# Separate completion semaphores for the two Gram-matrix stores, and a new order of work in the last block

A Trainium2 kernel in raw Bass, reviewed for correctness before it was run.

## The reference

~~~python
import numpy as np
import jax
import jax.numpy as jnp
def _softmax(x, axis=-1):
    return jax.nn.softmax(x, axis=axis)
def _gelu(x):
    return jax.nn.gelu(x, approximate=True)
def _silu(x):
    return jax.nn.silu(x)
def _sigmoid(x):
    return jax.nn.sigmoid(x)
def _layernorm(x, axis=-1, eps=1e-05):
    m = jnp.mean(x, axis=axis, keepdims=True)
    v = jnp.var(x, axis=axis, keepdims=True)
    return (x - m) / jnp.sqrt(v + eps)
def _scatter_add(tgt, idx, src, axis=0):
    return tgt.at[idx].add(src)
def _segment_sum(src, seg, n):
    return jax.ops.segment_sum(src, seg, n)
kernel_name = 'mk_dlrm_tower_d1_rec_r8_6264ca'
def setup_inputs(seed: int=0):
    np.random.seed(seed)
    _w = jnp.asarray
    def _rec_inputs():
        import jax
        import jax.numpy as jnp
        _tk = jax.random.key(seed)
        dense_ctx = jax.random.normal(jax.random.fold_in(_tk, 190), (2048, 16), jnp.float32)
        ids = jnp.stack([jax.random.randint(jax.random.fold_in(_tk, 200 + f), (2048,), 0, v, jnp.int32) for f, v in enumerate([12500, 1250, 1250, 12500, 12500, 1250, 1250, 1000, 1000, 12500, 125000, 1250, 12500, 12500, 12500, 12500, 1000, 1000, 1000, 1000, 1250, 1000, 1000, 1250, 1000, 1250, 1000])], axis=1)
        tbl_0 = 0.05 * jax.random.normal(jax.random.fold_in(_tk, 500 + 0), (12500, 128), jnp.float32)
        tbl_1 = 0.05 * jax.random.normal(jax.random.fold_in(_tk, 500 + 1), (1250, 128), jnp.float32)
        tbl_2 = 0.05 * jax.random.normal(jax.random.fold_in(_tk, 500 + 2), (1250, 128), jnp.float32)
        tbl_3 = 0.05 * jax.random.normal(jax.random.fold_in(_tk, 500 + 3), (12500, 128), jnp.float32)
        tbl_4 = 0.05 * jax.random.normal(jax.random.fold_in(_tk, 500 + 4), (12500, 128), jnp.float32)
        tbl_5 = 0.05 * jax.random.normal(jax.random.fold_in(_tk, 500 + 5), (1250, 128), jnp.float32)
        tbl_6 = 0.05 * jax.random.normal(jax.random.fold_in(_tk, 500 + 6), (1250, 128), jnp.float32)
        tbl_7 = 0.05 * jax.random.normal(jax.random.fold_in(_tk, 500 + 7), (1000, 128), jnp.float32)
        tbl_8 = 0.05 * jax.random.normal(jax.random.fold_in(_tk, 500 + 8), (1000, 128), jnp.float32)
        tbl_9 = 0.05 * jax.random.normal(jax.random.fold_in(_tk, 500 + 9), (12500, 128), jnp.float32)
        tbl_10 = 0.05 * jax.random.normal(jax.random.fold_in(_tk, 500 + 10), (125000, 128), jnp.float32)
        tbl_11 = 0.05 * jax.random.normal(jax.random.fold_in(_tk, 500 + 11), (1250, 128), jnp.float32)
        tbl_12 = 0.05 * jax.random.normal(jax.random.fold_in(_tk, 500 + 12), (12500, 128), jnp.float32)
        tbl_13 = 0.05 * jax.random.normal(jax.random.fold_in(_tk, 500 + 13), (12500, 128), jnp.float32)
        tbl_14 = 0.05 * jax.random.normal(jax.random.fold_in(_tk, 500 + 14), (12500, 128), jnp.float32)
        tbl_15 = 0.05 * jax.random.normal(jax.random.fold_in(_tk, 500 + 15), (12500, 128), jnp.float32)
        tbl_16 = 0.05 * jax.random.normal(jax.random.fold_in(_tk, 500 + 16), (1000, 128), jnp.float32)
        tbl_17 = 0.05 * jax.random.normal(jax.random.fold_in(_tk, 500 + 17), (1000, 128), jnp.float32)
        tbl_18 = 0.05 * jax.random.normal(jax.random.fold_in(_tk, 500 + 18), (1000, 128), jnp.float32)
        tbl_19 = 0.05 * jax.random.normal(jax.random.fold_in(_tk, 500 + 19), (1000, 128), jnp.float32)
        tbl_20 = 0.05 * jax.random.normal(jax.random.fold_in(_tk, 500 + 20), (1250, 128), jnp.float32)
        tbl_21 = 0.05 * jax.random.normal(jax.random.fold_in(_tk, 500 + 21), (1000, 128), jnp.float32)
        tbl_22 = 0.05 * jax.random.normal(jax.random.fold_in(_tk, 500 + 22), (1000, 128), jnp.float32)
        tbl_23 = 0.05 * jax.random.normal(jax.random.fold_in(_tk, 500 + 23), (1250, 128), jnp.float32)
        tbl_24 = 0.05 * jax.random.normal(jax.random.fold_in(_tk, 500 + 24), (1000, 128), jnp.float32)
        tbl_25 = 0.05 * jax.random.normal(jax.random.fold_in(_tk, 500 + 25), (1250, 128), jnp.float32)
        tbl_26 = 0.05 * jax.random.normal(jax.random.fold_in(_tk, 500 + 26), (1000, 128), jnp.float32)
        _rk = jax.random.fold_in(_tk, 7)
        W_top1 = 0.0521996 * jax.random.normal(jax.random.fold_in(_tk, 801), (367, 512), jnp.float32)
        W_top2 = 0.0441942 * jax.random.normal(jax.random.fold_in(_tk, 802), (512, 256), jnp.float32)
        W_top3 = 0.0625 * jax.random.normal(jax.random.fold_in(_tk, 803), (256, 1), jnp.float32)
        b_top1 = jnp.zeros((512,), jnp.float32)
        b_top2 = jnp.zeros((256,), jnp.float32)
        return (dense_ctx, ids, tbl_0, tbl_1, tbl_2, tbl_3, tbl_4, tbl_5, tbl_6, tbl_7, tbl_8, tbl_9, tbl_10, tbl_11, tbl_12, tbl_13, tbl_14, tbl_15, tbl_16, tbl_17, tbl_18, tbl_19, tbl_20, tbl_21, tbl_22, tbl_23, tbl_24, tbl_25, tbl_26, W_top1, b_top1, W_top2, b_top2, W_top3)
    dense_ctx, ids, tbl_0, tbl_1, tbl_2, tbl_3, tbl_4, tbl_5, tbl_6, tbl_7, tbl_8, tbl_9, tbl_10, tbl_11, tbl_12, tbl_13, tbl_14, tbl_15, tbl_16, tbl_17, tbl_18, tbl_19, tbl_20, tbl_21, tbl_22, tbl_23, tbl_24, tbl_25, tbl_26, W_top1, b_top1, W_top2, b_top2, W_top3 = _rec_inputs()
    def _L0_rec_setup():
        import jax, jax.numpy as jnp
        import numpy as np
        B, F, D = (2048, 27, 128)
        _TRIL_I, _TRIL_J = np.tril_indices(F, k=-1)
        key = jax.random.key(seed)
        features = jax.random.normal(key, (B, F, D), dtype=jnp.float32)
        return {'features': features}
    _L0_rec_all = _L0_rec_setup()
    _L0_rec_in = {k: v for k, v in _L0_rec_all.items() if k in ()}
    del _L0_rec_all
    return {'dense_ctx': dense_ctx, 'ids': ids, 'tbl_0': tbl_0, 'tbl_1': tbl_1, 'tbl_2': tbl_2, 'tbl_3': tbl_3, 'tbl_4': tbl_4, 'tbl_5': tbl_5, 'tbl_6': tbl_6, 'tbl_7': tbl_7, 'tbl_8': tbl_8, 'tbl_9': tbl_9, 'tbl_10': tbl_10, 'tbl_11': tbl_11, 'tbl_12': tbl_12, 'tbl_13': tbl_13, 'tbl_14': tbl_14, 'tbl_15': tbl_15, 'tbl_16': tbl_16, 'tbl_17': tbl_17, 'tbl_18': tbl_18, 'tbl_19': tbl_19, 'tbl_20': tbl_20, 'tbl_21': tbl_21, 'tbl_22': tbl_22, 'tbl_23': tbl_23, 'tbl_24': tbl_24, 'tbl_25': tbl_25, 'tbl_26': tbl_26, 'W_top1': W_top1, 'b_top1': b_top1, 'W_top2': W_top2, 'b_top2': b_top2, 'W_top3': W_top3}
def reference(dense_ctx, ids, tbl_0, tbl_1, tbl_2, tbl_3, tbl_4, tbl_5, tbl_6, tbl_7, tbl_8, tbl_9, tbl_10, tbl_11, tbl_12, tbl_13, tbl_14, tbl_15, tbl_16, tbl_17, tbl_18, tbl_19, tbl_20, tbl_21, tbl_22, tbl_23, tbl_24, tbl_25, tbl_26, W_top1, b_top1, W_top2, b_top2, W_top3):
    import jax
    import jax.numpy as jnp
    def _L0_rec_ref(features):
        import jax, jax.numpy as jnp
        import numpy as np
        B, F, D = (2048, 27, 128)
        _TRIL_I, _TRIL_J = np.tril_indices(F, k=-1)
        xactions = jnp.einsum('bfd,bgd->bfg', features, features)
        activations = xactions[:, _TRIL_I, _TRIL_J]
        return activations
    e = jnp.stack([tbl_0[ids[:, 0]], tbl_1[ids[:, 1]], tbl_2[ids[:, 2]], tbl_3[ids[:, 3]], tbl_4[ids[:, 4]], tbl_5[ids[:, 5]], tbl_6[ids[:, 6]], tbl_7[ids[:, 7]], tbl_8[ids[:, 8]], tbl_9[ids[:, 9]], tbl_10[ids[:, 10]], tbl_11[ids[:, 11]], tbl_12[ids[:, 12]], tbl_13[ids[:, 13]], tbl_14[ids[:, 14]], tbl_15[ids[:, 15]], tbl_16[ids[:, 16]], tbl_17[ids[:, 17]], tbl_18[ids[:, 18]], tbl_19[ids[:, 19]], tbl_20[ids[:, 20]], tbl_21[ids[:, 21]], tbl_22[ids[:, 22]], tbl_23[ids[:, 23]], tbl_24[ids[:, 24]], tbl_25[ids[:, 25]], tbl_26[ids[:, 26]]], axis=1)
    z = _L0_rec_ref(e)
    z = z.reshape(z.shape[0], -1)
    h = jnp.concatenate([z, dense_ctx], axis=1)
    h = jnp.maximum(h @ W_top1 + b_top1, 0.0)
    h = jnp.maximum(h @ W_top2 + b_top2, 0.0)
    y = h @ W_top3
    return y
_drawn_inputs = setup_inputs
def setup_inputs(seed=0):
    import zlib
    import numpy as np
    out = dict(_drawn_inputs(seed))
    spreads = {'b_top1': (0.0, 0.1), 'b_top2': (0.0, 0.1)}
    factors = {}
    for name, (base, spread) in spreads.items():
        noise = np.random.default_rng([zlib.crc32(name.encode()), seed]).standard_normal(out[name].shape)
        drawn = base * np.exp(spread * noise) if base else spread * noise
        out[name] = jnp.asarray(drawn.astype(out[name].dtype))
    for name, factor in factors.items():
        out[name] = (out[name] * factor).astype(out[name].dtype)
    return out
~~~

## The kernel before

This version passed the check below.

~~~python
import concourse.bass as bass
from concourse import mybir
from contextlib import ExitStack
VOCAB = [12500, 1250, 1250, 12500, 12500, 1250, 1250, 1000, 1000, 12500, 125000, 1250, 12500, 12500,
         12500, 12500, 1000, 1000, 1000, 1000, 1250, 1000, 1000, 1250, 1000, 1250, 1000]
F = len(VOCAB)
D = 128
SAMPLES = 2048
DENSE = 16
H1, H2 = 512, 256
P = 128
BLOCK = 256
BLOCKS = SAMPLES // BLOCK
HALVES = BLOCK // P
CHUNKS = 8
PICKED = [f for f in range(F) if VOCAB[f] == 1000][:9]
GATHERED = [f for f in range(F) if f not in PICKED]
ROWS = 1000 // CHUNKS
PLACES = GATHERED + PICKED
NG, NP = len(GATHERED), len(PICKED)
ROWS_T = F + NP
GROUP = 3
GROUPS = NG // GROUP
TBANKS = HALVES * GROUPS
PBANKS = (NP + 1) // 2
ONEHOTS = 4
QUADS = 4
SPAN = BLOCK // QUADS
HSPAN = P // QUADS
FILL = 16
GBANKS = BLOCK // (QUADS * FILL)
RING = (F - 1) // 2
WRAPPED = F + RING
ZCHUNKS = 3
AROWS = F // ZCHUNKS
ZROWS = AROWS * RING
DROWS = [0, 5, 11]
DFROM = [0, 0, 5]
N1, N2 = H1 // P, H2 // P
def pair_rows():
    rows = []
    for c in range(ZCHUNKS):
        for k in range(1, RING + 1):
            for a in range(c * AROWS, (c + 1) * AROWS):
                i, j = PLACES[a], PLACES[(a + k) % F]
                i, j = max(i, j), min(i, j)
                rows.append(i * (i - 1) // 2 + j)
    return rows
def row_of(place, p):
    return NP + place if p else F - 1 - place
def dlrm_tower(nc, ids_g, ids_p, tables, dense_t, w1_pairs, w1_dense, b1, w2, b2, w3, out):
    f32, f32r = mybir.dt.float32, mybir.dt.float32r
    i32, f16 = mybir.dt.int32, mybir.dt.float16
    ALU = mybir.AluOpType
    ACT = mybir.ActivationFunctionType
    ctx = ExitStack()
    with ctx:
        def sb(name, shape, dt):
            return ctx.enter_context(nc.sbuf_tensor(name, shape, dt))
        def pb(name):
            return ctx.enter_context(nc.psum_tensor(name, [P, 512], f32))
        def sem(name):
            return ctx.enter_context(nc.semaphore(name))
        idx = sb("idx", [P, 2, HALVES, NG], i32)
        emb = sb("emb", [P, 2, HALVES, NG, D], f32)
        emb_t = sb("emb_t", [P, ROWS_T, BLOCK], f32)
        parts = sb("parts", [ROWS, NP, 2, CHUNKS, D], f32r)
        ids_wide = sb("ids_wide", [ROWS, 2, 2 * BLOCK], i32)
        ids_half = sb("ids_half", [ROWS, 2, 2 * BLOCK], f16)
        row_int = sb("row_int", [P, CHUNKS], i32)
        row_no = sb("row_no", [P, CHUNKS], f32)
        onehot = sb("onehot", [ROWS, ONEHOTS, 2 * BLOCK], f32r)
        ident = sb("ident", [P, P], f32)
        gram = sb("gram", [P, F, SPAN], f32)
        z = sb("z", [P, ZCHUNKS, BLOCK], f32)
        z_parts = sb("z_parts", [P, 2, ZCHUNKS, BLOCK], f32r)
        w1_parts = sb("w1_parts", [P, 2, ZCHUNKS, H1], f32r)
        w2_parts = sb("w2_parts", [P, 2, N1, H2], f32r)
        w3_sb = sb("w3_sb", [P, N2], f32)
        b1_sb = sb("b1_sb", [P, N1], f32)
        b2_sb = sb("b2_sb", [P, N2], f32)
        hid = sb("hid", [P, 2, BLOCK], f32)
        hid1_parts = sb("hid1_parts", [P, 2, N1, BLOCK], f32r)
        y_sb = sb("y_sb", [P, BLOCKS, HALVES], f32)
        stage = emb_t[0:ROWS, NP:F].rearrange("p f s -> p (f s)")
        STAGES = (F - NP) * BLOCK // (CHUNKS * D)
        w1_stage = emb_t[:, F:ROWS_T].rearrange("p f s -> p (f s)")
        w2_stage = gram[:].rearrange("p f s -> p (f s)")
        gram_dram = nc.dram_tensor("gram_dram", (2, QUADS, 32, WRAPPED, SPAN), f32, kind="Internal").ap()
        p_turn = [pb(f"p_turn{i}") for i in range(2)]
        p_pick = [pb(f"p_pick{i}") for i in range(2)]
        p_gram = [pb(f"p_gram{i}") for i in range(2)]
        p_mlp = [pb(f"p_mlp{i}") for i in range(2)]
        table_in = [sem(f"table_in{i}") for i in range(STAGES)]
        weights_in = sem("weights_in")
        idx_in = [[sem(f"idx_in{p}{h}") for h in range(HALVES)] for p in range(2)]
        wide_in = [sem(f"wide_in{i}") for i in range(2)]
        gathers_begun = sem("gathers_begun")
        gathered = [[[sem(f"gathered{p}{h}{g}") for g in range(GROUPS)] for h in range(HALVES)]
                    for p in range(2)]
        z_in = [sem(f"z_in{c}") for c in range(ZCHUNKS)]
        z_in_last = sem("z_in_last")
        ident_zeroed = sem("ident_zeroed")
        ident_made = sem("ident_made")
        rows_counted = sem("rows_counted")
        rows_known = sem("rows_known")
        gram_zeroed = sem("gram_zeroed")
        table_high = sem("table_high")
        table_split = sem("table_split")
        weight_high = sem("weight_high")
        weight_split = sem("weight_split")
        ids_halved = sem("ids_halved")
        onehot_made = sem("onehot_made")
        onehot_used = sem("onehot_used")
        picked_copied = sem("picked_copied")
        turned = sem("turned")
        turned_copied = sem("turned_copied")
        odd_copied = sem("odd_copied")
        gram_done = sem("gram_done")
        gram_copied = sem("gram_copied")
        gram_stored = sem("gram_stored")
        z_high = sem("z_high")
        z_split = sem("z_split")
        sum1_done = sem("sum1_done")
        hid1_out = sem("hid1_out")
        hid1_high = sem("hid1_high")
        hid1_split = sem("hid1_split")
        sum2_done = sem("sum2_done")
        hid2_out = sem("hid2_out")
        y_done = sem("y_done")
        y_copied = sem("y_copied")
        y_stored = sem("y_stored")
        WEIGHT_LOADS = ZCHUNKS + 2 + 4
        WEIGHT_PIECES = ZCHUNKS + 1
        Z_LOADS = [QUADS + (d > 0) for d in DROWS]
        ZK = [ZROWS + d for d in DROWS]
        AHEAD = 3
        LAST = BLOCKS - 1
        turn_banks = p_turn + p_pick
        sum1_banks = p_mlp + p_pick
        def before(b, p, u):
            return b - 1, 1 - p, (u + p - 1)
        def after(b, p, u):
            return b + 1, 1 - p, (u + p)
        def embeddings(p, place, n, sample, samples):
            step = row_of(1, p) - row_of(0, p)
            return bass.AP(emb_t, row_of(place, p) * BLOCK + sample,
                           [[ROWS_T * BLOCK, P], [step * BLOCK, n]] + ([[1, samples]] if samples > 1 else []))
        def is_(b, n):
            return isinstance(b, int) and b == n
        def blocks(eng, step):
            step(0, 0, 0)
            with eng.Fori(0, BLOCKS // 2 - 1) as i:
                step(i * 2 + 1, 1, i)
                step(i * 2 + 2, 0, i + 1)
            step(BLOCKS - 1, 1, BLOCKS // 2 - 1)
        early, late = range(0, ONEHOTS), range(ONEHOTS, CHUNKS)
        def tables_of(w):
            return range(2 * w, min(2 * w + 2, NP))
        GROUP_PAIRS = [range(g, g + 2) for g in range(0, GROUPS, 2)]
        def load_pairs(eng, p, c, loaded):
            for q in range(QUADS):
                a = c * AROWS
                at = a if p else F - 1 - a
                step = WRAPPED if p else -WRAPPED
                pairs = bass.AP(gram_dram.tensor, (((p * QUADS + q) * 32 + at) * WRAPPED + a + 1) * SPAN,
                                [[SPAN, RING], [(step + 1) * SPAN, AROWS], [1, SPAN]])
                eng.dma_start(z[0:ZROWS, c, q * SPAN:(q + 1) * SPAN], pairs).then_inc(loaded, 16)
        block = ctx.enter_context(nc.Block())
        @block.sync
        def _(sp):
            def load_idx(b, p, h):
                sp.dma_start(idx[:, p, h], ids_g[bass.ds(b, 1), h].rearrange("o p g -> (o p) g"))\
                    .then_inc(idx_in[p][h], 16)
            def load_wide(b, p, w):
                n = len(tables_of(w))
                sp.dma_start(ids_wide[:, (p + w) % 2, 0:n * BLOCK],
                             ids_p[bass.ds(b, 1), 2 * w:2 * w + n].rearrange("o n s -> o (n s)")
                             .broadcast_to([ROWS, n * BLOCK])).then_inc(wide_in[(p + w) % 2], 16)
            def load_table(n):
                if n >= STAGES:
                    sp.wait_ge(table_split, n - STAGES + 1)
                sp.dma_start(stage[:, n % STAGES * CHUNKS * D:(n % STAGES + 1) * CHUNKS * D],
                             tables[PICKED[n]].rearrange("(p c) d -> p (c d)", c=CHUNKS))\
                    .then_inc(table_in[n % STAGES], 16)
            load_idx(0, 0, 0)
            load_idx(0, 0, 1)
            load_idx(1, 1, 0)
            for w in range(PBANKS):
                if w < PBANKS - 1:
                    if w >= 2:
                        sp.wait_ge(ids_halved, w - 1)
                    load_wide(0, 0, w)
                for n in tables_of(w):
                    load_table(n)
            for c in range(ZCHUNKS):
                sp.dma_start(w1_stage[0:ZROWS, c * H1:(c + 1) * H1], w1_pairs[c * ZROWS:(c + 1) * ZROWS, :])\
                    .then_inc(weights_in, 16)
                if DROWS[c]:
                    sp.dma_start(w1_stage[ZROWS:ZK[c], c * H1:(c + 1) * H1],
                                 w1_dense[DFROM[c]:DFROM[c] + DROWS[c], :]).then_inc(weights_in, 16)
            sp.dma_start(w2_stage[:, 0:N1 * H2].rearrange("p (k n) -> p k n", k=N1),
                         w2.rearrange("(k p) n -> p k n", p=P)).then_inc(weights_in, 16)
            with nc.allow_non_contiguous_dma(reason="small vectors, one value per partition"):
                sp.dma_start(w3_sb[:], w3.rearrange("(k p) o -> p (k o)", p=P)).then_inc(weights_in, 16)
                sp.dma_start(b1_sb[:], b1.rearrange("(k p) -> p k", p=P)).then_inc(weights_in, 16)
                sp.dma_start(b2_sb[:], b2.rearrange("(k p) -> p k", p=P)).then_inc(weights_in, 16)
            sp.wait_ge(ids_halved, PBANKS - 2)
            load_wide(0, 0, PBANKS - 1)
            for w in range(2):
                sp.wait_ge(ids_halved, PBANKS + w - 1)
                load_wide(1, 1, w)
            def load_z(b, p):
                sp.wait_ge(gram_stored, (b + 1) * 32)
                for c in range(ZCHUNKS):
                    load_pairs(sp, p, c, z_in[c])
                    if DROWS[c]:
                        load_dense(b, c)
            def load_dense(b, c):
                sp.dma_start(z[ZROWS:ZK[c], c],
                             dense_t[DFROM[c]:DFROM[c] + DROWS[c], bass.ds(b, 1), :]
                             .rearrange("d o s -> d (o s)")).then_inc(z_in[c], 16)
            def wide_ahead(b, p, w):
                sp.wait_ge(ids_halved, (b + 1) * PBANKS + (w - 1))
                if w < PBANKS:
                    load_wide(b + 1, 1 - p, w)
                else:
                    load_wide(b + 2, p, w - PBANKS)
            def step(b, p, u):
                more, has_old = not is_(b, BLOCKS - 1), not is_(b, 0)
                if more:
                    if has_old:
                        sp.wait_ge(turned, b * TBANKS)
                    load_idx(b + 1, 1 - p, 1)
                    wide_ahead(b, p, 2)
                if has_old:
                    old, old_p, _ = before(b, p, u)
                    load_z(old, old_p)
                if more:
                    wide_ahead(b, p, 3)
                    sp.wait_ge(turned, b * TBANKS + GROUPS)
                    load_idx(b + 2, p, 0)
                    for w in range(4, PBANKS + 2):
                        wide_ahead(b, p, w)
                sp.wait_ge(gram_copied, (b + 1) * GBANKS)
                rows = gram_dram[p].rearrange("q a b s -> (q a) b s")
                sp.dma_start(rows[:, 0:F], gram[:]).then_inc(gram_stored, 16)
                sp.dma_start(rows[:, F:WRAPPED], gram[:, 0:RING]).then_inc(gram_stored, 16)
            blocks(sp, step)
            sp.wait_ge(z_split, (BLOCKS - 1) * ZCHUNKS)
            for c in range(ZCHUNKS):
                if DROWS[c]:
                    load_dense(LAST, c)
            sp.wait_ge(gram_stored, BLOCKS * 32)
            for c in range(ZCHUNKS - 1):
                load_pairs(sp, 1, c, z_in[c])
            sp.wait_ge(idx_in[0][0], 16 * (BLOCKS // 2 + 1))
            for w in range(2):
                sp.wait_ge(wide_in[w], 16 * (BLOCKS * PBANKS // 2 + 1))
            sp.wait_ge(y_copied, BLOCKS + 1)
            sp.dma_start(out, y_sb[:].rearrange("p b h -> p (b h)")).then_inc(y_stored, 16)
            sp.wait_ge(y_stored, 16)
        @block.gpsimd
        def _(pool):
            pool.iota(row_int[:], pattern=[[1, CHUNKS]], base=0, channel_multiplier=CHUNKS)\
                .then_inc(rows_counted, 1)
            pool.memset(ident[:], 0.0).then_inc(ident_zeroed, 1)
            pool.wait_ge(ident_zeroed, 1)
            pool.affine_select(out=ident[:], in_=ident[:], compare_op=ALU.not_equal, fill=1.0, base=0,
                               pattern=[[-1, P]], channel_multiplier=1).then_inc(ident_made, 1)
            def step(b, p, u):
                for h in range(HALVES):
                    pool.wait_ge(idx_in[p][h], (u + 1) * 16)
                    pool.sem_inc(gathers_begun, 1)
                    for g in range(NG):
                        pool.indirect_dma_start(
                            emb[:, p, h, g], None, tables[GATHERED[g]],
                            bass.IndirectOffsetOnAxis(idx[:, p, h, g:g + 1], 0),
                        ).then_inc(gathered[p][h][g // GROUP], 16)
            blocks(pool, step)
            pool.wait_ge(z_split, LAST * ZCHUNKS)
            pool.wait_ge(gram_stored, BLOCKS * 32)
            load_pairs(pool, 1, ZCHUNKS - 1, z_in_last)
        @block.tensor
        def _(pe):
            def turn(b, p, u, h, groups):
                for g in groups:
                    r = h * GROUPS + g
                    pe.wait_ge(gathered[p][h][g], (u + 1) * (16 * GROUP))
                    if is_(b, LAST) and h == 1:
                        if g < 2:
                            pe.wait_ge(turned_copied, LAST * TBANKS + (r - 1))
                        elif g < 4:
                            pe.wait_ge(picked_copied, BLOCKS * PBANKS)
                        elif g % 2 == 0:
                            pe.wait_ge(turned_copied, LAST * TBANKS + GROUPS + (g - 4) // 2 + 1)
                        else:
                            pe.wait_ge(odd_copied, (g - 4) // 2 + 1)
                        bank = turn_banks[g % 4]
                    else:
                        if not (is_(b, 0) and r < 2):
                            pe.wait_ge(turned_copied, b * TBANKS + (r - 1))
                        bank = p_turn[r % 2]
                    for k in range(GROUP):
                        last = pe.transpose(bank[:, k * P:(k + 1) * P],
                                            emb[:, p, h, g * GROUP + k], ident[:])
                    last.then_inc(turned, 1)
            def grams(b, p, h, quarters):
                if is_(b, LAST) and h == 1:
                    pe.wait_ge(turned_copied, LAST * TBANKS + GROUPS + GROUPS // 2)
                    pe.wait_ge(odd_copied, GROUPS // 2)
                else:
                    pe.wait_ge(turned_copied, b * TBANKS + (h + 1) * GROUPS)
                if h == 0:
                    pe.wait_ge(picked_copied, (b + 1) * PBANKS)
                for part in quarters:
                    v = h * (HSPAN // FILL) + part
                    if not (is_(b, 0) and v < 2):
                        pe.wait_ge(gram_copied, b * GBANKS + (v - 1))
                    for k in range(FILL):
                        for q in range(QUADS):
                            s = h * P + q * HSPAN + part * FILL + k
                            e = emb_t[:, 0 if p == 0 else NP:F if p == 0 else ROWS_T, s]
                            last = pe.matmul(p_gram[v % 2][32 * q:32 * q + F, k * F:(k + 1) * F],
                                             e, e, start=True, stop=True)
                    last.then_inc(gram_done, 1)
            def pick(b, p, u, w, chunks=range(CHUNKS)):
                if is_(b, 0):
                    pe.wait_ge(table_split, tables_of(w)[-1] + 1)
                if chunks[0] == 0 and not (is_(b, 0) and w < 2):
                    pe.wait_ge(picked_copied, b * PBANKS + (w - 1))
                for c in chunks:
                    pe.wait_ge(onehot_made, b * (CHUNKS * PBANKS) + (CHUNKS * w + c + 1))
                    for n in tables_of(w):
                        cols = slice(n % 2 * BLOCK, (n % 2 + 1) * BLOCK)
                        for part in range(2):
                            last = pe.matmul(p_pick[(p + w) % 2][:, cols], parts[:, n, part, c],
                                             onehot[:, c % ONEHOTS, cols],
                                             start=c == 0 and part == 0 and n % 2 == 0,
                                             stop=c == CHUNKS - 1 and part == 1, skip_group_check=True)
                    last.then_inc(onehot_used, 1)
            def product1(bank, n, c):
                for wp, zp in ((0, 0), (0, 1), (1, 0)):
                    last = pe.matmul(bank[:, 0:BLOCK], w1_parts[0:ZK[c], wp, c, n * P:(n + 1) * P],
                                     z_parts[0:ZK[c], zp, c], start=c == 0 and wp == zp == 0,
                                     stop=c == ZCHUNKS - 1 and wp == 1)
                return last
            def layer1(b, p, u):
                pe.wait_ge(z_split, (b + 1) * ZCHUNKS)
                for n in range(N1):
                    if n == 0:
                        pe.wait_ge(y_copied, b + 1)
                    elif n >= 2:
                        pe.wait_ge(hid1_out, b * N1 + (n - 1))
                    for c in range(ZCHUNKS):
                        last = product1(p_mlp[n % 2], n, c)
                    last.then_inc(sum1_done, 1)
            def layer1_last():
                pe.wait_ge(y_copied, LAST + 1)
                for c in range(ZCHUNKS):
                    pe.wait_ge(z_split, LAST * ZCHUNKS + c + 1)
                    for n in range(N1):
                        last = product1(sum1_banks[n], n, c)
                        if c == ZCHUNKS - 1:
                            last.then_inc(sum1_done, 1)
            def product2(bank, m, n):
                for wp, hp in ((0, 0), (0, 1), (1, 0)):
                    last = pe.matmul(bank[:, 0:BLOCK], w2_parts[:, wp, n, m * P:(m + 1) * P],
                                     hid1_parts[:, hp, n], start=n == 0 and wp == hp == 0,
                                     stop=n == N1 - 1 and wp == 1)
                return last
            def layer2(b):
                pe.wait_ge(hid1_split, (b + 1) * N1)
                for m in range(N2):
                    for n in range(N1):
                        last = product2(p_mlp[m], m, n)
                    last.then_inc(sum2_done, 1)
            def layer2_last():
                for n in range(N1):
                    pe.wait_ge(hid1_split, LAST * N1 + n + 1)
                    for m in range(N2):
                        last = product2(p_turn[m], m, n)
                        if n == N1 - 1:
                            last.then_inc(sum2_done, 1)
            def layer3(b):
                pe.wait_ge(hid2_out, (b + 1) * N2)
                for s in range(HALVES):
                    for m in range(N2):
                        last = pe.matmul(p_mlp[0][:, s:s + 1], hid[:, m, s * P:(s + 1) * P],
                                         w3_sb[:, m:m + 1], start=m == 0, stop=m == N2 - 1)
                last.then_inc(y_done, 1)
            def step(b, p, u):
                nxt, old = after(b, p, u), before(b, p, u)
                turn(b, p, u, 0, GROUP_PAIRS[0])
                pick(b, p, u, 3, early)
                turn(b, p, u, 0, GROUP_PAIRS[1])
                pick(b, p, u, 3, late)
                turn(b, p, u, 0, GROUP_PAIRS[2])
                pick(b, p, u, 4)
                if is_(b, LAST):
                    turn(b, p, u, 1, GROUP_PAIRS[0])
                    grams(b, p, 0, range(2))
                    turn(b, p, u, 1, GROUP_PAIRS[1])
                    layer1(*old)
                    turn(b, p, u, 1, GROUP_PAIRS[2])
                    grams(b, p, 1, range(2))
                    layer2(old[0])
                    layer3(old[0])
                    return
                has_old = not is_(b, 0)
                pick(*nxt, 0, early)
                grams(b, p, 0, range(2))
                turn(b, p, u, 1, GROUP_PAIRS[0])
                pick(*nxt, 0, late)
                turn(b, p, u, 1, GROUP_PAIRS[1])
                pick(*nxt, 1)
                if has_old:
                    layer1(*old)
                turn(b, p, u, 1, GROUP_PAIRS[2])
                pick(*nxt, 2)
                if has_old:
                    layer2(old[0])
                    grams(b, p, 1, range(1))
                    layer3(old[0])
                    grams(b, p, 1, range(1, 2))
                else:
                    grams(b, p, 1, range(2))
                    pe.wait_ge(weight_split, WEIGHT_PIECES)
            pe.wait_ge(ident_made, 1)
            pe.wait_ge(gram_zeroed, 1)
            for w in range(AHEAD):
                pick(0, 0, 0, w)
            blocks(pe, step)
            layer1_last()
            layer2_last()
            layer3(LAST)
        @block.scalar
        def _(act):
            def halve_ids(b, p, u, w):
                cols = slice(0, len(tables_of(w)) * BLOCK)
                s = (p + w) % 2
                act.wait_ge(wide_in[s], u * (16 * PBANKS) + 16 * ((PBANKS * p + w) // 2 + 1))
                act.activation(ids_half[:, s, cols], ids_wide[:, s, cols], ACT.Copy).then_inc(ids_halved, 1)
            def copy_picked(b, p, w):
                n = tables_of(w)
                act.wait_ge(onehot_used, b * (CHUNKS * PBANKS) + CHUNKS * (w + 1))
                act.activation(embeddings(p, NG + n[0], len(n), 0, BLOCK),
                               p_pick[(p + w) % 2][:, 0:len(n) * BLOCK].rearrange("p (n s) -> p n s", s=BLOCK),
                               ACT.Copy).then_inc(picked_copied, 1)
            def copy_turned(b, p, h, groups):
                for g in groups:
                    r = h * GROUPS + g
                    shared = is_(b, LAST) and h == 1
                    if shared and g % 2:
                        continue
                    act.wait_ge(turned, b * TBANKS + (r + 1))
                    bank = turn_banks[g % 4] if shared else p_turn[r % 2]
                    act.activation(embeddings(p, g * GROUP, GROUP, h * P, P),
                                   bank[:, 0:GROUP * P].rearrange("p (k s) -> p k s", k=GROUP),
                                   ACT.Copy).then_inc(turned_copied, 1)
            def copy_gram(b, p, h):
                for part in range(HSPAN // FILL):
                    v = h * (HSPAN // FILL) + part
                    act.wait_ge(gram_done, b * GBANKS + (v + 1))
                    if v == 0 and not is_(b, 0):
                        act.wait_ge(gram_stored, b * 32)
                    columns = bass.AP(gram, (0 if p else F - 1) * SPAN + v * FILL,
                                      [[F * SPAN, P], [SPAN if p else -SPAN, F], [1, FILL]])
                    act.activation(columns, p_gram[v % 2][:, 0:FILL * F].rearrange("p (k f) -> p f k", f=F),
                                   ACT.Copy)\
                        .then_inc(gram_copied, 1)
            def high_of_z(b):
                if is_(b, BLOCKS - 1):
                    act.wait_ge(sum1_done, b * N1)
                for c in range(ZCHUNKS):
                    if is_(b, LAST) and c == ZCHUNKS - 1:
                        act.wait_ge(z_in[c], 16 * (BLOCKS * Z_LOADS[c] - QUADS))
                        act.wait_ge(z_in_last, 16 * QUADS)
                    else:
                        act.wait_ge(z_in[c], (b + 1) * (16 * Z_LOADS[c]))
                    act.activation(z_parts[0:ZK[c], 0, c], z[0:ZK[c], c], ACT.Copy).then_inc(z_high, 1)
            def layer1_out(b):
                for n in range(N1):
                    act.wait_ge(sum1_done, b * N1 + (n + 1))
                    if n >= 2:
                        act.wait_ge(hid1_split, b * N1 + (n - 1))
                    bank = sum1_banks[n] if is_(b, LAST) else p_mlp[n % 2]
                    act.activation(hid[:, n % 2], bank[:, 0:BLOCK], ACT.Relu, bias=b1_sb[:, n:n + 1])\
                        .then_inc(hid1_out, 1)
                    act.wait_ge(hid1_out, b * N1 + (n + 1))
                    act.activation(hid1_parts[:, 0, n], hid[:, n % 2], ACT.Copy).then_inc(hid1_high, 1)
            def layer2_out(b):
                for m in range(N2):
                    act.wait_ge(sum2_done, b * N2 + (m + 1))
                    bank = p_turn[m] if is_(b, LAST) else p_mlp[m]
                    act.activation(hid[:, m], bank[:, 0:BLOCK], ACT.Relu, bias=b2_sb[:, m:m + 1])\
                        .then_inc(hid2_out, 1)
            def high_of_weights():
                act.wait_ge(weights_in, 16 * WEIGHT_LOADS)
                for c in range(ZCHUNKS):
                    act.activation(w1_parts[0:ZK[c], 0, c], w1_stage[0:ZK[c], c * H1:(c + 1) * H1], ACT.Copy)\
                        .then_inc(weight_high, 1)
                act.activation(w2_parts[:, 0].rearrange("p k n -> p (k n)"), w2_stage[:, 0:N1 * H2], ACT.Copy)\
                    .then_inc(weight_high, 1)
            def finish_pick(b, p, u, w):
                copy_picked(b, p, w)
                if w + 2 < PBANKS:
                    halve_ids(b, p, u, w + 2)
                elif not is_(b, LAST):
                    halve_ids(*after(b, p, u), w + 2 - PBANKS)
            for w in range(PBANKS):
                for n in tables_of(w):
                    act.wait_ge(table_in[n % STAGES], 16 * (n // STAGES + 1))
                    act.activation(parts[:, n, 0].rearrange("p c d -> p (c d)"),
                                   stage[:, n % STAGES * CHUNKS * D:(n % STAGES + 1) * CHUNKS * D], ACT.Copy)\
                        .then_inc(table_high, 1)
                    if n == 2 * w:
                        if w >= 2:
                            finish_pick(0, 0, 0, w - 2)
                        else:
                            halve_ids(0, 0, 0, w)
            def step(b, p, u):
                nxt, old = after(b, p, u), before(b, p, u)
                has_old = not is_(b, 0)
                if not has_old:
                    act.wait_ge(table_split, NP)
                copy_turned(b, p, 0, GROUP_PAIRS[0])
                copy_turned(b, p, 0, GROUP_PAIRS[1])
                finish_pick(b, p, u, 3)
                copy_turned(b, p, 0, GROUP_PAIRS[2])
                finish_pick(b, p, u, 4)
                if is_(b, LAST):
                    copy_turned(b, p, 1, GROUP_PAIRS[0])
                    copy_gram(b, p, 0)
                    copy_turned(b, p, 1, GROUP_PAIRS[1])
                    high_of_z(old[0])
                    layer1_out(old[0])
                    copy_turned(b, p, 1, GROUP_PAIRS[2])
                    copy_gram(b, p, 1)
                    layer2_out(old[0])
                    return
                if not has_old:
                    high_of_weights()
                    act.wait_ge(weight_split, WEIGHT_PIECES)
                copy_gram(b, p, 0)
                copy_turned(b, p, 1, GROUP_PAIRS[0])
                finish_pick(*nxt, 0)
                copy_turned(b, p, 1, GROUP_PAIRS[1])
                if has_old:
                    high_of_z(old[0])
                finish_pick(*nxt, 1)
                if has_old:
                    layer1_out(old[0])
                copy_turned(b, p, 1, GROUP_PAIRS[2])
                finish_pick(*nxt, 2)
                if has_old:
                    layer2_out(old[0])
                copy_gram(b, p, 1)
            blocks(act, step)
            high_of_z(BLOCKS - 1)
            layer1_out(BLOCKS - 1)
            layer2_out(BLOCKS - 1)
        @block.vector
        def _(dve):
            def make(b, p, w, chunks):
                cols = slice(0, len(tables_of(w)) * BLOCK)
                if chunks[0] == 0:
                    dve.wait_ge(ids_halved, b * PBANKS + (w + 1))
                for c in chunks:
                    if not (is_(b, 0) and w == 0 and c < ONEHOTS):
                        dve.wait_ge(onehot_used, b * (CHUNKS * PBANKS) + (CHUNKS * w + c - ONEHOTS + 1))
                    dve.tensor_scalar(onehot[:, c % ONEHOTS, cols], ids_half[:, (p + w) % 2, cols],
                                      row_no[0:ROWS, c:c + 1], None, ALU.is_equal).then_inc(onehot_made, 1)
            def copy_odd(groups):
                for g in groups:
                    if g % 2:
                        dve.wait_ge(turned, LAST * TBANKS + GROUPS + g + 1)
                        dve.tensor_copy(embeddings(1, g * GROUP, GROUP, P, P),
                                        turn_banks[g % 4][:, 0:GROUP * P].rearrange("p (k s) -> p k s", k=GROUP))\
                            .then_inc(odd_copied, 1)
            def low_of_z(b):
                for c in range(ZCHUNKS):
                    dve.wait_ge(z_high, b * ZCHUNKS + (c + 1))
                    dve.tensor_tensor(z_parts[0:ZK[c], 1, c], z[0:ZK[c], c],
                                      z_parts[0:ZK[c], 0, c].bitcast(f32), ALU.subtract).then_inc(z_split, 1)
            def low_of_hid1(b):
                for n in range(N1):
                    dve.wait_ge(hid1_high, b * N1 + (n + 1))
                    dve.tensor_tensor(hid1_parts[:, 1, n], hid[:, n % 2], hid1_parts[:, 0, n].bitcast(f32),
                                      ALU.subtract).then_inc(hid1_split, 1)
            def copy_y(b):
                dve.wait_ge(y_done, b + 1)
                dve.tensor_copy(y_sb[:, bass.ds(b, 1)].rearrange("p o h -> p (o h)"),
                                p_mlp[0][:, 0:HALVES]).then_inc(y_copied, 1)
            dve.memset(y_sb[:], 0.0).then_inc(y_copied, 1)
            dve.memset(p_gram[0][:], 0.0)
            dve.memset(p_gram[1][:], 0.0).then_inc(gram_zeroed, 1)
            dve.wait_ge(rows_counted, 1)
            dve.tensor_copy(row_no[:], row_int[:]).then_inc(rows_known, 1)
            dve.wait_ge(rows_known, 1)
            for w in range(PBANKS):
                for n in tables_of(w):
                    dve.wait_ge(table_high, n + 1)
                    dve.tensor_tensor(parts[:, n, 1].rearrange("p c d -> p (c d)"),
                                      stage[:, n % STAGES * CHUNKS * D:(n % STAGES + 1) * CHUNKS * D],
                                      parts[:, n, 0].rearrange("p c d -> p (c d)").bitcast(f32),
                                      ALU.subtract).then_inc(table_split, 1)
                if w < AHEAD:
                    make(0, 0, w, range(CHUNKS))
            def low_of_weights():
                dve.wait_ge(weight_high, WEIGHT_PIECES)
                for c in range(ZCHUNKS):
                    dve.tensor_tensor(w1_parts[0:ZK[c], 1, c], w1_stage[0:ZK[c], c * H1:(c + 1) * H1],
                                      w1_parts[0:ZK[c], 0, c].bitcast(f32), ALU.subtract)\
                        .then_inc(weight_split, 1)
                dve.tensor_tensor(w2_parts[:, 1].rearrange("p k n -> p (k n)"), w2_stage[:, 0:N1 * H2],
                                  w2_parts[:, 0].rearrange("p k n -> p (k n)").bitcast(f32),
                                  ALU.subtract).then_inc(weight_split, 1)
            def step(b, p, u):
                nxt, nxt_p, _ = after(b, p, u)
                old, _, _ = before(b, p, u)
                has_old = not is_(b, 0)
                for w in range(AHEAD, PBANKS):
                    make(b, p, w, range(CHUNKS))
                if is_(b, LAST):
                    copy_odd(GROUP_PAIRS[0])
                    copy_odd(GROUP_PAIRS[1])
                    low_of_z(old)
                    low_of_hid1(old)
                    copy_odd(GROUP_PAIRS[2])
                    copy_y(old)
                    return
                make(nxt, nxt_p, 0, early)
                if not has_old:
                    low_of_weights()
                make(nxt, nxt_p, 0, late)
                make(nxt, nxt_p, 1, range(CHUNKS))
                if has_old:
                    low_of_z(old)
                make(nxt, nxt_p, 2, early)
                if has_old:
                    low_of_hid1(old)
                make(nxt, nxt_p, 2, late)
                if has_old:
                    copy_y(old)
            blocks(dve, step)
            low_of_z(BLOCKS - 1)
            low_of_hid1(BLOCKS - 1)
            copy_y(BLOCKS - 1)
def kernel(**inputs):
    import numpy as _np
    import concourse.bacc as _bacc
    from concourse import mybir as _mybir
    from concourse.bass_utils import run_bass_kernel_spmd as _run
    nc = _bacc.Bacc("TRN2", target_bir_lowering=False, num_devices=1)
    given = {n: _np.asarray(a) for n, a in inputs.items()}
    padded = _np.concatenate([given["ids"], _np.zeros((BLOCK, F), given["ids"].dtype)])
    laid = {
        "ids_g": padded[:, GATHERED].reshape(BLOCKS + 1, HALVES, P, NG),
        "ids_p": padded[:, PICKED].reshape(BLOCKS + 1, BLOCK, NP).transpose(0, 2, 1),
        "dense_t": given["dense_ctx"].reshape(BLOCKS, HALVES, QUADS, HSPAN, DENSE)
        .transpose(4, 0, 2, 1, 3).reshape(DENSE, BLOCKS, BLOCK),
        "w1_pairs": given["W_top1"][pair_rows()],
        "w1_dense": given["W_top1"][F * (F - 1) // 2:],
        "b1": given["b_top1"], "w2": given["W_top2"], "b2": given["b_top2"], "w3": given["W_top3"],
    }
    laid |= {f"tbl_{f}": given[f"tbl_{f}"] for f in range(F)}
    arrays, ap = {}, {}
    for name, a in laid.items():
        a = _np.ascontiguousarray(a)
        arrays[f"in_{name}"] = a
        ap[name] = nc.dram_tensor(f"in_{name}", a.shape, _mybir.dt.from_np(a.dtype), kind="ExternalInput").ap()
    out = nc.dram_tensor("out_y", (P, BLOCKS * HALVES), _mybir.dt.float32, kind="ExternalOutput").ap()
    dlrm_tower(nc, ap["ids_g"], ap["ids_p"], [ap[f"tbl_{f}"] for f in range(F)], ap["dense_t"],
               ap["w1_pairs"], ap["w1_dense"], ap["b1"], ap["w2"], ap["b2"], ap["w3"], out)
    y = _run(nc, [arrays], core_ids=[0]).results[0]["out_y"]
    y = y.reshape(QUADS // HALVES, HALVES, HSPAN, BLOCKS, HALVES).transpose(3, 1, 4, 0, 2)
    return _np.ascontiguousarray(y.reshape(SAMPLES, 1))
~~~

## The change

The Gram matrix of each block goes to DRAM in two stores, the 27 columns and then a repeat of the first 13. Each store now has its own semaphore, so the first third of the pair loads can start as soon as the main store has landed, without waiting for the repeat. In the last block the previous block's first layer moves ahead of the remaining transposes on the tensor, scalar and vector engines. Its second layer is held until the last block's main Gram store has landed, so that it fills the DRAM round trip before the final tower.

~~~diff
--- before.py
+++ after.py
@@ -118,8 +118,9 @@
         odd_copied = sem("odd_copied")
         gram_done = sem("gram_done")
         gram_copied = sem("gram_copied")
         gram_stored = sem("gram_stored")
+        wrap_stored = sem("wrap_stored")
         z_high = sem("z_high")
         z_split = sem("z_split")
         sum1_done = sem("sum1_done")
         hid1_out = sem("hid1_out")
@@ -210,10 +211,12 @@
             for w in range(2):
                 sp.wait_ge(ids_halved, PBANKS + w - 1)
                 load_wide(1, 1, w)
             def load_z(b, p):
-                sp.wait_ge(gram_stored, (b + 1) * 32)
+                sp.wait_ge(gram_stored, (b + 1) * 16)
                 for c in range(ZCHUNKS):
+                    if c == 1:
+                        sp.wait_ge(wrap_stored, (b + 1) * 16)
                     load_pairs(sp, p, c, z_in[c])
                     if DROWS[c]:
                         load_dense(b, c)
             def load_dense(b, c):
@@ -244,16 +247,18 @@
                         wide_ahead(b, p, w)
                 sp.wait_ge(gram_copied, (b + 1) * GBANKS)
                 rows = gram_dram[p].rearrange("q a b s -> (q a) b s")
                 sp.dma_start(rows[:, 0:F], gram[:]).then_inc(gram_stored, 16)
-                sp.dma_start(rows[:, F:WRAPPED], gram[:, 0:RING]).then_inc(gram_stored, 16)
+                sp.dma_start(rows[:, F:WRAPPED], gram[:, 0:RING]).then_inc(wrap_stored, 16)
             blocks(sp, step)
             sp.wait_ge(z_split, (BLOCKS - 1) * ZCHUNKS)
             for c in range(ZCHUNKS):
                 if DROWS[c]:
                     load_dense(LAST, c)
-            sp.wait_ge(gram_stored, BLOCKS * 32)
+            sp.wait_ge(gram_stored, BLOCKS * 16)
             for c in range(ZCHUNKS - 1):
+                if c == 1:
+                    sp.wait_ge(wrap_stored, BLOCKS * 16)
                 load_pairs(sp, 1, c, z_in[c])
             sp.wait_ge(idx_in[0][0], 16 * (BLOCKS // 2 + 1))
             for w in range(2):
                 sp.wait_ge(wide_in[w], 16 * (BLOCKS * PBANKS // 2 + 1))
@@ -278,9 +283,10 @@
                             bass.IndirectOffsetOnAxis(idx[:, p, h, g:g + 1], 0),
                         ).then_inc(gathered[p][h][g // GROUP], 16)
             blocks(pool, step)
             pool.wait_ge(z_split, LAST * ZCHUNKS)
-            pool.wait_ge(gram_stored, BLOCKS * 32)
+            pool.wait_ge(gram_stored, BLOCKS * 16)
+            pool.wait_ge(wrap_stored, BLOCKS * 16)
             load_pairs(pool, 1, ZCHUNKS - 1, z_in_last)
         @block.tensor
         def _(pe):
             def turn(b, p, u, h, groups):
@@ -399,12 +405,13 @@
                 pick(b, p, u, 4)
                 if is_(b, LAST):
                     turn(b, p, u, 1, GROUP_PAIRS[0])
                     grams(b, p, 0, range(2))
+                    layer1(*old)
                     turn(b, p, u, 1, GROUP_PAIRS[1])
-                    layer1(*old)
                     turn(b, p, u, 1, GROUP_PAIRS[2])
                     grams(b, p, 1, range(2))
+                    pe.wait_ge(gram_stored, BLOCKS * 16)
                     layer2(old[0])
                     layer3(old[0])
                     return
                 has_old = not is_(b, 0)
@@ -462,9 +469,10 @@
                 for part in range(HSPAN // FILL):
                     v = h * (HSPAN // FILL) + part
                     act.wait_ge(gram_done, b * GBANKS + (v + 1))
                     if v == 0 and not is_(b, 0):
-                        act.wait_ge(gram_stored, b * 32)
+                        act.wait_ge(gram_stored, b * 16)
+                        act.wait_ge(wrap_stored, b * 16)
                     columns = bass.AP(gram, (0 if p else F - 1) * SPAN + v * FILL,
                                       [[F * SPAN, P], [SPAN if p else -SPAN, F], [1, FILL]])
                     act.activation(columns, p_gram[v % 2][:, 0:FILL * F].rearrange("p (k f) -> p f k", f=F),
                                    ACT.Copy)\
@@ -531,11 +539,11 @@
                 finish_pick(b, p, u, 4)
                 if is_(b, LAST):
                     copy_turned(b, p, 1, GROUP_PAIRS[0])
                     copy_gram(b, p, 0)
-                    copy_turned(b, p, 1, GROUP_PAIRS[1])
                     high_of_z(old[0])
                     layer1_out(old[0])
+                    copy_turned(b, p, 1, GROUP_PAIRS[1])
                     copy_turned(b, p, 1, GROUP_PAIRS[2])
                     copy_gram(b, p, 1)
                     layer2_out(old[0])
                     return
@@ -623,11 +631,11 @@
                 for w in range(AHEAD, PBANKS):
                     make(b, p, w, range(CHUNKS))
                 if is_(b, LAST):
                     copy_odd(GROUP_PAIRS[0])
-                    copy_odd(GROUP_PAIRS[1])
                     low_of_z(old)
                     low_of_hid1(old)
+                    copy_odd(GROUP_PAIRS[1])
                     copy_odd(GROUP_PAIRS[2])
                     copy_y(old)
                     return
                 make(nxt, nxt_p, 0, early)
~~~

## The check

The check is the build for the chip, then a run in the instruction-level simulator with its race detector on. The run must end, and the outputs must be finite and agree with the reference within bounds. The ways it can end:

A. it passes
B. a data race: two accesses to the same memory (SBUF, PSUM or DRAM) that nothing orders, a PSUM bank conflict among them
C. a semaphore race: a wait that different increments can meet, or an increment or clear that is not ordered with a wait and can change what the wait sees
D. deadlock or hang: instructions wait on each other for ever, whether the build finds the cycle, the simulator stops, or the run times out
E. NaN or inf turns up in an output or on the way
F. wrong values: finite, but they differ from the reference by more than the check allows
G. a read of memory that was never written or still holds another tile's data, or an access out of bounds
H. the build refuses the kernel: no space, an operand or instruction that the hardware rules do not allow, or a check of the builder such as low-precision accumulation
I. the chip stops the program with an error

## The review, before the run

**Chunk 0 without the wrap store (least trusted place).** `load_z` now waits `gram_stored` for `(b + 1) * 16`, loads chunk 0, and waits `wrap_stored` only at `c == 1`.
- `load_pairs` reads columns `a + 1` to `a + RING`. For c=0, a runs 0..8, so the columns are 1..21, below F=27. For p=0 the row descends while the column ascends, giving the same range.
- The wrap store writes columns 27..39, so the bytes are disjoint.
- Chunk 1 (a up to 17) reaches column 30 and chunk 2 reaches 39. Both come after the wrap wait.
- The accesses interleave in address. The two stores already interleaved, unordered, in the version that passed, so a detector that compares only address extents is unlikely.

**Counts.** Each store adds 16 per block, on its own semaphore.
- The scalar engine waits both at `b * 16` before rewriting `gram`, so neither store still reads it.
- Block b+1's stores wait `gram_copied`, which follows that scalar wait. Two blocks' increments therefore never mix on one semaphore.
- The tail waits both at 128. SP takes `wrap_stored` before chunk 1, and Pool takes both before chunk 2. No `* 32` wait remains.

**Reuse of `z` and `gram_dram`.**
- SP has already waited `gram_copied` for the preceding block. On the scalar queue that block's second `copy_gram` follows `layer1_out`, whose `sum1_done` follows `z_split`. The old `z` has been read before new loads start.
- The last block waits `z_split` at 21 explicitly.
- `gram_dram` alternates by parity, and its earlier reads finish through `z_in` first.

**Last block, cycles.** The tensor order is turn g0,g1; grams half 0; layer1(6); turn g2..g5; grams half 1; `gram_stored` 128; layer2; layer3.
- layer1 needs `z_split` 21. The vector engine reaches `low_of_z` after g1, which is already turned. The scalar engine reaches `high_of_z` after `copy_gram` half 0, whose grams are issued earlier.
- SP's `load_z(6)` waits only for 112 on both store semaphores, from step 6.
- layer1 n=2,3 wait `hid1_out`, and `layer1_out` n=2,3 wait `hid1_split`. The vector engine runs `low_of_hid1` directly after `low_of_z`, so no engine needs g2..g5 while inside layer 1. All three queues moved consistently.
- The new tensor wait needs scalar `copy_gram` half 1 and then the SP store. The scalar engine reaches that copy before `layer2_out`. SP waits for nothing from layer 2 before storing.

**PSUM banks.**
- g2,g3 take `p_pick` after `picked_copied` 40.
- g4 takes `p_turn[0]` after `turned_copied` 84+7, which is g0's copy. g5 takes `p_turn[1]` after `odd_copied` 1, which is g1's copy.
- Half-1 grams wait `turned_copied` 84+9 and `odd_copied` 3. The copies keep their order, so these counts mean the same as before. They also free `p_pick` and `p_turn` for `layer1_last` and `layer2_last`.
- layer1(6) uses `p_mlp` after `y_copied` 7. `layer1_last` waits `y_copied` 8.

**Other buffers.**
- `emb_t`: the moved copies write samples 128 and up. Half-0 grams read samples below 128, and the previous block's grams precede the turns on the tensor queue.
- `z_parts`: `high_of_z(LAST)` waits `sum1_done` 28.
- `hid` and `hid1_parts`: rewritten for the last block only after `sum1_done` increments that follow layer2(6) and layer3(6) on the tensor queue.

**Shapes, numerics, build.** No operand, dtype or access pattern changed. There is one more semaphore, and one more scalar wait on a loop expression of a kind already used. The arithmetic is the same in another order of issue.

Chances: A 90%, B 4%, C 1%, D 2%, E 0.5%, F 1%, G 0.5%, H 0.5%, I 0.5%.
Forecast: A

## The result

The version passed the check.

## Which parts matter

Each of these was run through the same check:

- the change without its part at lines 214 to 248 (from `sp.wait_ge(gram_stored, (b + 1) * 32)`) of the kernel before: failed with a semaphore race ("SemaphoreRace: Activation (I-3609) waits for semaphore $158 gram_stored >= 16, which can be met by SP (I-104) (incremented it to 16) and also by SP (I-105) (incremented it to 32): on hardware the wait may pass after either.")
- the change without its part at lines 254 to 256 (from `sp.wait_ge(gram_stored, BLOCKS * 32)`) of the kernel before: deadlocked ("DeadlockException: Deadlock detected! / simulate(): machine quiescent with 50 timeline(s) still parked — deadlock: /   core 0 I-328: parked on SemWait { wait: SyncWait { sync_type: semaphore, id: 158, ant_name: Some("gram_stored"), wait_mode: sem_ge_imm, wait_value: Some(256), wait_reg: None }, receive_overhead_ns: 0 }")
- the change without its part at lines 282 to 407 (from `pool.wait_ge(gram_stored, BLOCKS * 32)`) of the kernel before: deadlocked ("DeadlockException: Deadlock detected! / simulate(): machine quiescent with 51 timeline(s) still parked — deadlock: /   core 0 I-3407: parked on DeviceAcquire { device: Engine { engine: PE, component: WAIT_STAGE }, role: OTHER, parts: DeviceParts { mask: 65535, mode: 0 } }")

## Why

The change holds because each DRAM store became its own countable event, every waiter was restated in the new counts, and the three engine queues were reordered together in the last block.

**Two stores, two semaphores.** The store of `rows[:, 0:F]` adds 16 to `gram_stored` per block, and the store of `rows[:, F:WRAPPED]` adds 16 to `wrap_stored`. Before block b's copy into `gram`, the scalar engine waits both at `b * 16`. Block b's stores sit on the sync queue behind `sp.wait_ge(gram_copied, (b + 1) * GBANKS)`, which needs that copy. Each count therefore has one meaning.

The first left-out run decides this. With `load_z` and the stores unchanged, both stores still increment `gram_stored`. The scalar wait for 16 is then reported as "can be met by SP (I-104) (incremented it to 16) and also by SP (I-105) (incremented it to 32)".

**Totals at the tail.** Eight blocks give 8 × 16 = 128 on each semaphore. With the sync engine's tail part left out, that queue issues both stores of all eight blocks in `blocks(sp, step)` and then waits, further down the same queue, for 256. The parked wait shows `gram_stored` with value 256, a count nothing left in the program could supply.

The third run also deadlocked, but it reverted two things: Pool's wait of `BLOCKS * 32` and the tensor engine's last-block part. Pool's wait comes after its own blocks, and the sync engine's stores that should meet it stop at 128. Its chunk-2 loads then never start, and the scalar wait on `z_in_last` never passes. That is enough to hang. The printed line shows only a parked PE instruction, so whether the tensor order adds anything is not settled. By reading, the old tensor order alone closes no cycle.

**Chunk 0 ahead of the repeat.** `load_pairs` reads columns a+1 to a+13. Chunk 0 has a = 0..8, so it reads columns 1..21, all written by the main store. Chunk 1 reaches column 30 and needs the repeat, hence `if c == 1:`. Moving that wait to `c == 2` would let chunk 1 read columns 27..30 beside the store that writes them (not run). The race detector accepted chunk 0 beside the repeat store.

**The last block's order.** The tensor engine now runs `layer1(*old)` before transposes g2..g5. `layer1` waits for `z_split` 21, which needs the scalar engine's `high_of_z` and the vector engine's `low_of_z`. Both engines moved their copies of pair g2, g3 behind layer 1.

Had `copy_odd(GROUP_PAIRS[1])` stayed ahead of `low_of_z` on the vector queue, it would wait for `turned` 94 from g3. On the tensor queue g3 stands behind `layer1`, which waits for `low_of_z`: a cycle (not run). The same argument holds for `copy_turned` on the scalar engine (not run).

**Bank counts.** Copies keep their order within each queue, so the existing waits keep their meaning: `turned_copied` 91 is g0's copy, and 93 with `odd_copied` 3 covers all of the second half.

**The new tensor wait.** `pe.wait_ge(gram_stored, BLOCKS * 16)` follows the second-half `grams` call. The final store needs `gram_copied` 32, which needs that call's `gram_done`. Placed above the call, the wait would block its own supplier (not run). No operand of `layer2` or `layer3` depends on it; it sets when they, and the work behind them on that queue, issue.

The evidence does not show whether the kernel became faster.

## On a chip

The Trainium skill's "DMA: Bandwidth & Descriptors" says only the full completion count shows that a DMA's data has landed, and the waits on these stores ask for full counts, with one semaphore for each of a block's two stores. Whether the earlier chunk-0 loads and the delayed second layer save time on a chip is open; nothing shown measures it.

## The review in hindsight

The forecast was right. Three steps decided it.

"The tail waits both at 128" with "No `* 32` wait remains" is what the two deadlocked runs test: both left a wait for 256 in the code. "Each store adds 16 per block, on its own semaphore" is the property the semaphore-race run loses when both stores share `gram_stored`.

The column count, "the columns are 1..21, below F=27", closed the place named as least trusted, and the pass agrees with it.

"All three queues moved consistently" rested on tracing layer 1's needs on each queue, and the pass agrees. No run isolates that reorder, because the tensor order was left out together with Pool's wait. The review shows no real flaw.

## What to carry to other kernels

When one semaphore shared by two DMAs is split, list every wait on it in every engine, decide which of the two DMAs each wait needs, and recompute each total: one wait left at the old sum hung this kernel, and lowered waits without split increments were a semaphore race. When a load is released after only part of the stores, compute the exact columns it reads against what each store writes. When work is moved ahead on one engine's queue, trace the queues that supply and drain it to see whether they must move too.
